# A change to a kernel

A Trainium2 kernel in raw Bass. Each change is traced through the code before it is run; then its result is given, and at the end why.

## The inputs

From the reference program:

~~~python
kernel_name = 'mk_lm_tower_d1_tok_ids512_r4_48e948'
~~~

The reference program's inputs, by name, type and shape:

~~~text
x: int32 [16, 512]
L0_tok_emb_table: float32 [16, 89]
L0_tok_proj_w: float32 [528, 39]
L0_tok_proj_b: float32 [39]
L0_attn_W_qkv: float32 [128, 384]
L0_attn_b_qkv: float32 [384]
L0_attn_W_out: float32 [128, 128]
L0_attn_b_out: float32 [128]
L0_ffn_router_w: float32 [128, 8]
L0_ffn_router_b: float32 [8]
L0_ffn_Wi: float32 [8, 128, 512]
L0_ffn_Wh: float32 [8, 128, 512]
L0_ffn_b: float32 [8, 512]
L0_ffn_Wo: float32 [8, 128, 128]
L0_ffn_bo: float32 [8, 128]
~~~

## The kernel

This version passes the check below. Parts that the changes do not touch are left out, as marked.

~~~python
import concourse.bass as bass
from collections import namedtuple
from concourse import mybir
from contextlib import ExitStack
def lm_tower_kernel(nc, x_ids, frame_ids, emb_table, proj_w, proj_b, w_qkv, b_qkv, w_out, b_out,
                    router_w, router_b, wi, wh, b_lstm, wo, bo,
                    dft, vocab_col, vocab_rows, frame_rows, ident_dram, head_ones, band, parity, expert_m8, out):
    f32, f16, bf16, i32 = mybir.dt.float32, mybir.dt.float16, mybir.dt.bfloat16, mybir.dt.int32
    u16 = mybir.dt.uint16
    ALU = mybir.AluOpType
    ACT = mybir.ActivationFunctionType
    X = mybir.AxisListType.X
    P = 128
    STEPS, SEQ = x_ids.shape
    VOCAB, D_EMB = 16, 89
    D = w_out.shape[0]
    D_ENC = D - D_EMB
    NFFT, NFREQ = dft.shape[0], dft.shape[2]
    NFR = SEQ // NFFT + 1
    HEADS, DH = 8, 16
    NW = 64
    TF = SEQ - NW
    CH = TF // NW
    PAD = 8
    QB = 16
    KB = QB + 2 * PAD
    NBLK = TF // QB
    HB = NBLK // 2
    E = wi.shape[0]
    K = 2
    TILES = SEQ // P
    EPS = 1e-5
    W_SCALE, V_SCALE = 2.0 ** 6, 2.0 ** 8
    UNSCALE = 1.0 / (W_SCALE * V_SCALE)
    I, F, G, O = 0, 1, 2, 3
    ORDER = (I, G, F, O)
    HI, LO = 0, 1
    NG = 4
    Q_SCALE = 2.0 ** 4
    SP_AT = dict(ids=-16, qbd=-3, vz=1, rows=25, wrow=28)
    PE_AT = dict(emb=-10, xT=-6, qkv=-5, summary=-2, window=0, feature=6, values=12, proj=15, projT=16, x2T=19,
                 logits=21, maskT=25)
    ACT_AT = dict(h=-10, xT=-6, qkv=-5, split=-4, summary=0, window=3, pr_hi=7, feature=8, proj=15, x2T=19,
                  choice=21, maskT=25)
    DVE_AT = dict(onehot=-14, moments=-9, xn=-8, pw=-4, q_lo=-4, kv_lo=-3, v_win=-2, w_max=-1, s_max=1, s_sub=2, w_sum=3,
                  w_out=4, s_sum=5, s_norm=6, f_max=7, p_lo=8, p_T=9, f_sum=10, f_part=10, attn=13,
                  moments2=16, xn2=17, x_lo=20, choice1=21, choice2=21, weights=22)
    EARLY = 16
    LAG = 16
    MASKS_AT = 26
    YT_AT, YBACK_AT, YADD_AT = 5, 6, 7
    WT0 = 64
    XM_AT = 30
    ENC0 = 32
    ctx = ExitStack()
    with ctx:
        def sb(name, shape, dt=f32):
            return ctx.enter_context(nc.sbuf_tensor(name, shape, dt))
        def pb(name, shape, dt=f32):
            return ctx.enter_context(nc.psum_tensor(name, shape, dt))
        def sem(name):
            return ctx.enter_context(nc.semaphore(name))
        wi_sb = sb("wi_sb", [P, E, 2, 4 * P], f16)
        wh_sb = sb("wh_sb", [P, E, 4 * P])
        wo_sb = sb("wo_sb", [P, E, P])
        bias_sb = sb("bias_sb", [P, E, 4])
        C = sb("C", [P, E, K * SEQ])
        H = sb("H", [P, E, K * SEQ])
# ... lines 69 to 75 left out
        roww = sb("roww", [P, 2, SEQ])
        z32 = sb("z32", [P, SEQ])
        rows = sb("rows", [P, SEQ])
        table = sb("table", [ENC0 + NFR, D])
# ... lines 80 to 106 left out
        state0 = sb("state0", [P, 3, E])
        yT_sb = attn[:, :]
        wqkv_sb = sb("wqkv_sb", [P, 3 * D])
        bqkv_sb = sb("bqkv_sb", [P, 3])
        wout_sb = sb("wout_sb", [P, D])
        rw_sb = sb("rw_sb", [P, E])
        rb_sb = sb("rb_sb", [P, E])
        bo_sb = sb("bo_sb", [P, D])
        bout_sb = sb("bout_sb", [P, 1])
        ident = sb("ident", [P, P])
        identb = sb("identb", [P, P], bf16)
        hones = sb("hones", [P, P])
        band_sb = sb("band_sb", [P, KB], f32)
# ... lines 120 to 125 left out
        gates = pb("gates", [P, 2, K * SEQ])
        yp = pb("yp", [P, SEQ])
        FB = pb("FB", [P, SEQ])
        FA = pb("FA", [P, 2, SEQ])
        Place = namedtuple("Place", "rows table h_sb stats mv veps rstd xn xnT qT kw kf vw vf prod ids ew red red2 red3 oW diag diag16 vwin pr prT vwj vp vp16 khl wred attn x32 lg m4 mkw mk_sel mk_swap mw mrow wT qz pr16 prT16 FA FB")
        def place(FA, FB, rows, table, h_sb, stats, mv, veps, rstd, xn, xnT, qT, kw, kf, vw, vf, prod, ew, red, red2, red3, oW,
                  diag, vwin, pr, wred, attn, m4):
# ... lines 133 to 135 left out
            lg = pr[:, 0:8 * TILES * E].rearrange("p (i t e) -> p i t e", i=8, t=TILES)
            mkw = pr[:, 256:256 + TILES * (WT0 + E)].rearrange("p (t e) -> p t e", t=TILES)
            mk_sel, mk_swap = mkw[:, :, 0:E], mkw[:, :, E:2 * E]
            mw = mkw[:, :, WT0:WT0 + E]
            mrow = ew[0:K * E, 0:SEQ // 2].bitcast(f16)
            wT = rows[WT0:WT0 + E, :]
            qz = pr[:, :].bitcast(f16).rearrange("p (j c q v) -> p j c q v", j=NBLK, c=2, v=2)
            pr16, prT16 = pair16(pr[:, :], NBLK * KB), pair16(prT[:, :], NBLK * KB)
# ... lines 144 to 148 left out
            diag16 = diag[:, :, :, :].rearrange("p j g d -> p (j g d)").bitcast(f16) \
                .rearrange("p (j m v) -> p j m v", j=NBLK, v=2)
            return Place(rows, table, h_sb, stats, mv, veps, rstd, xn, xnT, qT, kw, kf, vw, vf, prod, ids, ew, red, red2, red3, oW, diag, diag16, vwin, pr, prT, vwj, vp, vp16, khl, wred, attn, x32, lg, m4, mkw, mk_sel, mk_swap, mw, mrow, wT, qz, pr16, prT16, FA, FB)
        tokens = lambda ap: ap.rearrange("p (t d) -> p t d", t=TILES)
        small, few = C[:, 5, 0:SEQ], C[:, 6, 0:SEQ]
        rows0, table0 = Cx[:, 0:SEQ], Cx[0:ENC0 + NFR, SEQ:SEQ + D]
        diag0_flat = wh_sb[:, :, :].rearrange("p e n -> p (e n)")[:, 0:NBLK * NG * 2 * DH]
        kf0, vf0 = H[:, 3, 0:TF + 2 * PAD], H[:, 4, 0:TF + 2 * PAD]
        places = [
            place(gates[:, 0, :].rearrange("p (r n) -> p r n", r=2), gates[:, 1, 0:SEQ], rows0, table0, tokens(C[:, 4, 0:SEQ]),
                  few[:, 0:6 * TILES].rearrange("p (t a) -> p t a", t=TILES),
# ... lines 160 to 170 left out
        def gate_at(gate, e):
            return {I: e % 2, G: 2 + e % 2, F: 4, O: 5}[gate]
        TANH_C = gate_at(F, 0)
        NBJ = STEPS * NFR
# ... lines 175 to 177 left out
        VH, GP = VOCAB // 2, 64
# ... lines 179 to 189 left out
        SC = 384
        NSC = VH * NBJ // SC
        sq = [tmp[0:NP2, 0:2, b * SEQ:b * SEQ + SC] for b in range(2)]
        enc_dram = nc.dram_tensor("enc_scratch", (NBJ, D_ENC), f32, kind="Internal").ap()
        mask_dram = nc.dram_tensor("mask_scratch", (STEPS, K * E, SEQ), f16, kind="Internal").ap()
        mw_dram = nc.dram_tensor("mw_scratch", (STEPS, E, SEQ), f32, kind="Internal").ap()
# ... lines 196 to 237 left out
        s_row_in = [sem("s_row_in0"), sem("s_row_in1")]
        s_z = sem("s_z")
        s_wohalf = sem("s_wohalf")
        s_y = sem("s_y")
        s_yT = sem("s_yT")
        s_yback = sem("s_yback")
        s_yadd = sem("s_yadd")
        s_out = sem("s_out")
        names = """ids enc onehot emb hsb bnst bnag veps rstd xn xnTp xnT qp kp vp q k v qbd vwin vz
            pw sw mw dw ew rw iw ow owr ow_c pf sf mf df ef rf if_ uf S mS dS eS rS iS prT O of0
            khi vhi qhi qlo klo vlo pn phi plo cf attn projT projS proj h2 bnst2 bnag2 veps2 rstd2 xn2 x2p xhi x32 xlo lgp lg m1 eq1 ix1 im1 k1 l2 m2
            eq2 ix2 im2 k2 dd ed sd w0 w1 wa wb sel ne sw_ mwc mwp mrow wT mout wout ybo"""
        S = {n: sem("f_" + n) for n in names.split()}
        def is_zero(b):
            return isinstance(b, int) and b == 0
        def is_one(b):
            return isinstance(b, int) and b == 1
        def run_front(front, t, s):
            if s == -1:
                front(t, 0)
                if t - LAG >= -EARLY:
                    front(t - LAG, 1)
                return
            if s == 0 and t < LAG:
                front(t + NG * E - LAG, 1)
            if 0 < s < STEPS - 1:
                front(t, s + 1)
            if s + 2 < STEPS and t >= NG * E - EARLY:
                front(t - NG * E, s + 2)
        def run_steps(step):
            for s in range(STEPS):
                step(s, s % 2, s == 0, s == STEPS - 1)
        def gates_to(s, e, g):
            if s == 0:
                return e * (NG - 1) + (g + 1 if g < 2 else NG - 1)
            return E * (NG - 1) + ((s - 1) * E + e) * NG + g + 1
        def width(s):
            return SEQ if s in (0, STEPS - 1) else K * SEQ
        def copies_to(s, e):
            n, full = (s - 1) * E + e + 1, (STEPS - 2) * E
            return 16 * (K * min(n, full) + max(0, n - full))
        def row(ap):
            return ap.rearrange("(a n) -> a n", a=1)
        def col(ap):
            return ap.rearrange("(n a) -> n a", a=1)
        consts = [
            (wqkv_sb[:, :], w_qkv), (bqkv_sb[:, :], b_qkv), (wout_sb[:, :], w_out),
            (rw_sb[:, :], router_w), (rb_sb[:, :], row(router_b).to_broadcast([P, E])), (bo_sb[WT0:WT0 + E, :], bo),
            (bout_sb[:, :], col(b_out)), (ident[:, :], ident_dram), (hones[:, :], head_ones), (band_sb[:, :], band),
            (par_sb[:, :], parity), (m8_sb[:, :], expert_m8), (vcol[:, :], vocab_col),
            (bias_sb[:, :, :], b_lstm),
# ... lines 289 to 292 left out
        def _(sp):
            def load(dst, src, s):
                sp.dma_start(dst, src).then_inc(s, 16)
# ... lines 296 to 302 left out
            for dst, src in consts:
                load(dst, src, s_const)
            load(places[0].ids, x_ids[0:1, :].to_broadcast([VOCAB, SEQ]), S["ids"])
            load(wi_st.rearrange("p a (b n) -> p (a b) n", b=2), wi.rearrange("e i n -> i e n"), s_wi_load)
            sp.wait_ge(s_enc_sb, 2)
# ... lines 308 to 311 left out
            load(table[0:ENC0 + NFR, :], emb_table, s_wo_load)
            load(wo_sb[:, :, :], wo.rearrange("e i n -> i e n"), s_wo_load)
            sp.wait_ge(s_enc_out, 32)
            def front(t, b):
                B = places[min(b, 1)]
                if t == SP_AT["ids"] and b:
                    sp_ids(b)
                if t == SP_AT["qbd"]:
                    sp.wait_ge(S["qlo"], b + 1)
                    if b >= 2:
                        sp.wait_ge(S["O"], b)
                    else:
                        sp.wait_ge(s_zero, b + 1)
                        if b:
# ... lines 326 to 342 left out
                if t == SP_AT["wrow"]:
                    sp.wait_ge(S["wT"], b + 1)
                    if b:
                        sp.wait_ge(S["wout"], 16 * b)
                    load(mw_dram[b, :, :], B.wT, S["wout"])
            def sp_ids(b):
                B = places[min(b, 1)]
# ... lines 350 to 356 left out
                sp.wait_ge(s_enc_out, 32)
                load(B.ids, x_ids[bass.ds(b, 1), :].to_broadcast([VOCAB, SEQ]), S["ids"])
                load(B.table[ENC0:ENC0 + NFR, D_EMB:D],
                     enc_dram.rearrange("(b j) o -> b j o", j=NFR)[bass.ds(b, 1), :, :].rearrange("a j o -> (a j) o"),
                     S["enc"])
            def mask_in(s, e):
# ... lines 363 to 372 left out
                sp.dma_start(masks[:, e % 2, :, :], src.rearrange("(a k) t -> a k t", a=1)
                             .to_broadcast([P, K, SEQ])).then_inc(s_mask_in[e % 2], 16)
            def rows_in(s, e):
                if e == 0:
                    sp.wait_ge(S["wout"], (s + 1) * 16)
                n = s * E + e
                if n >= 2:
                    sp.wait_ge(s_z, n - 1)
                sp.dma_start(roww[:, e % 2, :], mw_dram[s, e:e + 1, :].to_broadcast([P, SEQ])) \
                    .then_inc(s_row_in[e % 2], 16)
            def copy_c(s, e):
                n = (s - 1) * E + e
                sp.wait_ge(s_c, n + 1)
                if n:
                    sp.wait_ge(s_c_swap, n)
                if s == 1:
                    sp.wait_ge(s_fill, 2 * E)
                    sp.wait_ge(S["ybo"], 1)
                    sp.wait_ge(S["wout"], 16)
                for k in range(width(s) // SEQ):
                    sp.dma_start(Cx[:, k * SEQ:(k + 1) * SEQ], C[:, e, (1 - k) * SEQ:(2 - k) * SEQ]).then_inc(s_c_copy, 16)
            def copy_h(s, e):
                n = (s - 1) * E + e
                sp.wait_ge(s_h, n + 1)
                if n:
                    sp.wait_ge(s_h_swap, n)
                if s == 1:
                    sp.wait_ge(s_fill, 2 * E)
                for k in range(width(s) // SEQ):
                    sp.dma_start(Hx[:, k * SEQ:(k + 1) * SEQ], H[:, e, (1 - k) * SEQ:(2 - k) * SEQ]).then_inc(s_h_copy, 16)
            def store(s, par):
                sp.wait_ge(s_yadd, s + 1)
                sp.wait_ge(s_enc_out, 32)
                sp.dma_start(out[bass.ds(s, 1), :, :].rearrange("a (t p) d -> p (a t) d", p=P),
                             h2[:, par, :, :]).then_inc(s_out, 16)
            def store_halves():
                s, n = STEPS - 1, TILES // 2
                for r in range(2):
                    sp.wait_ge(s_yadd, s + 1 + r)
                    sp.dma_start(out[s, r * n * P:(r + 1) * n * P, :].rearrange("(t p) d -> p t d", p=P),
                                 h2[:, s % 2, r * n:(r + 1) * n, :]).then_inc(s_out, 16)
            def step(s, par, first, last):
                for t in range(NG * E):
                    e, g = t // NG, t % NG
                    if t == 9 and not first:
                        store(s - 1, 1 - par)
                    run_front(front, t, s)
                    if g == 0 and e < E - 1 and not first:
                        copy_c(s, e + 1)
                    elif g == 0 and e == E - 1 and not last:
                        copy_c(s + 1, 0)
                    if g == 1 and e < E - 2:
                        mask_in(s, e + 2)
                    if g == 2 and e < E - 2 and not first:
                        copy_h(s, e + 2)
                    elif g == 2 and e >= E - 2 and not last:
                        copy_h(s + 1, e + 2 - E)
                    if t in (MASKS_AT, MASKS_AT + 1) and not last:
                        mask_in(s + 1, t - MASKS_AT)
                    if g == 3 and e < E - 1:
                        rows_in(s, e + 1)
                    elif g == 3 and not last:
                        rows_in(s + 1, 0)
# ... lines 436 to 444 left out
            store_halves()
            sp.wait_ge(s_out, 16 * (STEPS + 1))
        @block.tensor
        def _(pe):
            mm = nc.tensor.matmul
            def keep_busy(n):
                for _ in range(n):
                    mm(yp[:, :], zeros[:, 0:P], zeros[:, 0:SEQ], start=True, stop=True)
            zeros = xnT[:, :].bitcast(f16)
            pe.wait_ge(s_warm, 1)
            keep_busy(9)
            pe.wait_ge(s_dft_lo, 1)
            for c in range(NSC):
# ... lines 458 to 460 left out
                for r in range(2):
                    for g in range(2):
                        at = GP if g == 0 else 0
                        for v in (HI, LO):
                            last = mm(gates[0:NP2, c % 2, r * SEQ:r * SEQ + SC], dftz[:, v, r, at:at + NP2],
                                      onehot64[:, g * VH * NBJ + c * SC:g * VH * NBJ + (c + 1) * SC],
                                      start=(g == 0 and v == HI), stop=(g == 1 and v == LO))
# ... lines 468 to 471 left out
            for v in range(VH):
                last = mm(FA[0:D_ENC, 0, 0:NBJ], pw_sb[:, v * D_ENC:(v + 1) * D_ENC], mag[:, v * NBJ:(v + 1) * NBJ],
                          start=(v == 0), stop=(v == VH - 1))
            last.then_inc(s_encT, 1)
            pe.wait_ge(s_const, 16 * len(consts))
            pe.wait_ge(s_encT_sb, 1)
            for (c0, n, at) in ((0, P, 0), (P, NBJ - P, 64)):
                last = nc.tensor.transpose(FA[0:n, 1, at:at + D_ENC], encT[:, c0:c0 + n], ident[0:D_ENC, 0:D_ENC])
            last.then_inc(s_enc, 1)
            def front(t, b):
                B = places[min(b, 1)]
                b1 = b + 1
                if t == PE_AT["emb"]:
# ... lines 485 to 490 left out
                    for i in range(TILES):
                        last = mm(B.FA[:, 0, i * D:(i + 1) * D], B.rows[0:ENC0 + NFR, i * P:(i + 1) * P], B.table[:, :],
                                  start=True, stop=True)
                    last.then_inc(S["emb"], 1)
                if t == PE_AT["xT"]:
                    pe.wait_ge(S["xn"], b1)
                    pe.wait_ge(S["hsb"], b1)
                    for i in range(TILES):
                        last = nc.tensor.transpose(B.FA[:, 0, i * P:(i + 1) * P], B.xn[:, i, :], ident[:, :])
                    last.then_inc(S["xnTp"], 1)
                if t == PE_AT["qkv"]:
                    pe.wait_ge(S["xnT"], b1)
                    if b >= 2:
                        pe.wait_ge(S["mrow"], b)
                        pe.wait_ge(S["wT"], b)
                    for j, dst, s in ((0, B.FA[:, 0, :], "qp"), (1, B.FA[:, 1, :], "kp"), (2, B.FB[:, :], "vp")):
                        mm(dst, wqkv_sb[:, j * D:(j + 1) * D], B.xnT[:, :], start=True, stop=True).then_inc(S[s], 1)
                if t == PE_AT["summary"]:
                    pe.wait_ge(S["pw"], b1)
                    pe.wait_ge(S["v"], b1)
                    mm(B.FB[:, :], hones[:, :], B.prod[:, :], start=True, stop=True).then_inc(S["sw"], 1)
                if t == PE_AT["window"]:
                    pe.wait_ge(S["qbd"], 64 * b1)
                    pe.wait_ge(S["klo"], b1)
                    for r in range(2):
                        mm(B.FA[:, r, 0:HB * KB], identb[:, :],
                           bandb[:, :].rearrange("p (a k) -> p a k", a=1).to_broadcast([P, HB, KB]),
                           start=True, stop=False, skip_group_check=True)
                        for jj in range(HB):
                            j = r * HB + jj
                            for qv, kv in ((HI, HI), (HI, LO), (LO, HI)):
                                last = mm(B.FA[:, r, jj * KB:(jj + 1) * KB], B.diag16[:, j, :, qv],
                                          B.khl[:, kv, j * QB:j * QB + KB], start=False,
                                          stop=(jj == HB - 1 and qv == LO), skip_group_check=True)
                    last.then_inc(S["S"], 1)
                if t == PE_AT["feature"]:
                    pe.wait_ge(S["pf"], b1)
                    mm(B.FB[:, 0:TF], hones[:, :], B.prod[:, 0:TF], start=True, stop=True).then_inc(S["sf"], 1)
                if t == PE_AT["values"]:
                    pe.wait_ge(S["prT"], b1)
                    pe.wait_ge(S["vz"], 64 * b1)
                    for j in range(NBLK):
                        for vv, pv in ((HI, HI), (HI, LO), (LO, HI)):
                            last = mm(B.FA[:, j // HB, (j % HB) * KB:(j % HB + 1) * KB], B.diag16[:, j, :, vv],
                                      B.prT16[:, j * KB:(j + 1) * KB, pv], start=(vv == HI and pv == HI), stop=(vv == LO))
                    last.then_inc(S["O"], 1)
                if t == PE_AT["proj"]:
                    pe.wait_ge(S["attn"], b1)
                    mm(B.FA[:, 1, :], wout_sb[:, :], B.attn[:, :], start=True, stop=True).then_inc(S["projT"], 1)
                if t == PE_AT["projT"]:
                    pe.wait_ge(S["projS"], b1)
                    for i in range(TILES):
                        last = nc.tensor.transpose(B.FB[:, i * D:(i + 1) * D], B.xnT[:, i * P:(i + 1) * P], ident[:, :])
                    last.then_inc(S["proj"], 1)
                if t == PE_AT["x2T"]:
                    pe.wait_ge(S["xn2"], b1)
                    for i in range(TILES):
                        last = nc.tensor.transpose(B.FB[:, i * P:(i + 1) * P], B.xn[:, i, :], ident[:, :])
                    last.then_inc(S["x2p"], 1)
                if t == PE_AT["logits"]:
                    pe.wait_ge(S["x32"], b1)
                    pe.wait_ge(S["attn"], b1)
                    for i in range(TILES):
                        last = mm(B.FA[:, 1, i * E:(i + 1) * E], B.x32[:, i * P:(i + 1) * P], rw_sb[:, :], start=True, stop=True)
                    last.then_inc(S["lgp"], 1)
                if t == PE_AT["maskT"]:
                    pe.wait_ge(S["mwc"], b1)
                    pe.wait_ge(S["xlo"], b1)
                    for i in range(TILES):
                        last = nc.tensor.transpose(B.FB[0:WT0 + E, i * P:(i + 1) * P], B.mkw[:, i, :], ident[:, :])
                    last.then_inc(S["mwp"], 1)
            def unit_gate(s, e, g, first):
                gate = ORDER[g]
                n = gates_to(s, e, g)
                slot = (n - 1) % 2
                if n > 2:
                    pe.wait_ge(s_tanh, n - 2)
                if g == 0:
                    pe.wait_ge(s_xm, s * E + e + 1)
                    if not first:
                        pe.wait_ge(s_h_swap, s * E + e - E + 1)
                rows_of = slice(gate * P, (gate + 1) * P)
                fed, other = gates[:, slot, 0:SEQ], gates[:, slot, SEQ:2 * SEQ]
                for wpart, vpart in ((HI, HI), (HI, LO), (LO, HI)):
                    last = mm(fed, wi_sb[:, e, wpart, rows_of], xm[:, e % 2, vpart, :],
                              start=(wpart == HI and vpart == HI), stop=(first and wpart == LO))
                if not first:
                    last = mm(fed, wh_sb[:, e, rows_of], H[:, e, 0:SEQ], start=False, stop=True)
                if width(s) > SEQ:
                    last = mm(other, wh_sb[:, e, rows_of], H[:, e, SEQ:2 * SEQ], start=True, stop=True)
                last.then_inc(s_gate, 1)
            def unit_y(s, e):
                pe.wait_ge(s_z, s * E + e + 1)
                mm(yp[:, :], wo_sb[:, e, :], z32[:, :], start=False, stop=(e == (E - 3 if s == STEPS - 1 else E - 1))).then_inc(s_y, 1)
            def y_bias(s):
                pe.wait_ge(S["wT"], s + 1)
                if s:
                    pe.wait_ge(s_yadd, s)
                mm(yp[:, :], bo_sb[WT0:WT0 + E, :], places[min(s, 1)].wT, start=True, stop=False).then_inc(S["ybo"], 1)
            y_at = lambda i: FA[:, 2 * i // TILES, i % (TILES // 2) * P:(i % (TILES // 2) + 1) * P]
            def y_rows_zero():
                nil = identb[0:1, P // 2:P].rearrange("p (a k) -> p a k", a=1).to_broadcast([1, TILES, P // 2])
                for r in range(2):
                    mm(FA[:, r, 0:SEQ // 2], identb[0:1, :], nil, start=True, stop=False, skip_group_check=True)
            def y_rows(e, i, w, stop):
                return mm(y_at(i), w[:, i * P:(i + 1) * P], wo_sb[:, e, :],
                          start=False, stop=stop, skip_group_check=True)
            def y_rows_last():
                for r in range(2):
                    pe.wait_ge(s_z, STEPS * E + r)
                    for i in range(r * TILES // 2, (r + 1) * TILES // 2):
                        last = y_rows(E - 1, i, H[:, E - 1, 0:SEQ], i % (TILES // 2) == TILES // 2 - 1)
                    last.then_inc(s_yback, 1)
            def y_back(s):
                pe.wait_ge(s_yT, s + 1)
                for i in range(TILES):
                    last = nc.tensor.transpose(yp[:, i * P:(i + 1) * P], yT_sb[:, i * P:(i + 1) * P], ident[:, :])
                last.then_inc(s_yback, 1)
            def step(s, par, first, last):
                if s == 1:
                    pe.wait_ge(s_wh, 3)
                for t in range(NG * E):
                    e, g = t // NG, t % NG
                    if not first or ORDER[g] != F:
                        unit_gate(s, e, g, first)
                    if g == 1 and e == 2:
                        y_bias(s)
                        unit_y(s, 0)
                    if g == 0 and e > 2:
                        unit_y(s, e - 2)
                    elif g == 0 and e < 2 and not first:
                        unit_y(s - 1, e - 2 + E)
                    if t == YBACK_AT and not first:
                        y_back(s - 1)
                    run_front(front, t, s)
            pe.wait_ge(s_const, 16 * len(consts))
            pe.wait_ge(s_pad, 1)
            pe.wait_ge(s_prep, 3)
            def busy_ones(n):
                for _ in range(n):
                    mm(yp[:, :], identb[:, :], identb[:, :].rearrange("p (a k) -> p a k", a=1)
                       .to_broadcast([P, TILES, P]), start=True, stop=True)
            BUSY = {PE_AT["emb"]: 14, PE_AT["qkv"]: 3, PE_AT["summary"]: 18, PE_AT["window"]: 19,
                    PE_AT["feature"]: 12, PE_AT["values"]: 3, PE_AT["projT"]: 15, PE_AT["logits"]: 11,
                    PE_AT["maskT"]: 11, PE_AT["emb"] + NG * E: 13}
            busy_ones(5)
            for t in range(-EARLY, NG * E):
                run_front(front, t, -1)
                busy_ones(BUSY.get(t, 0))
            pe.wait_ge(s_wlo, 3)
            pe.wait_ge(s_wohalf, 1)
            run_steps(step)
            y_rows_zero()
            pe.wait_ge(s_z, STEPS * E - 1)
            for i in range(TILES):
                y_rows(E - 2, i, z32, False)
            pe.wait_ge(s_yT, STEPS)
            for i in range(TILES):
                mm(y_at(i), yT_sb[:, i * P:(i + 1) * P], ident[:, :],
                   start=False, stop=False, skip_group_check=True)
            y_rows_last()
        @block.scalar
        def _(act):
            A = nc.scalar.activation
            act.dma_start(dft_sb, dft.rearrange("n c f -> n (c f)")).then_inc(s_dft_in, 16)
            act.wait_ge(s_pad, 1)
            A(red[:, 0:1], kf[:, 0:1], ACT.Sqrt)
            act.wait_ge(s_dft_in, 16)
            act.wait_ge(s_dz, 1)
            A(dftz[:, HI, :, GP:NP2], dft_sb.rearrange("n (r f) -> n r f", r=2), ACT.Copy, scale=V_SCALE).then_inc(s_dft_hi, 1)
            for c in range(NSC):
                act.wait_ge(s_dft, 2 * c + 2)
                if c >= 2:
                    act.wait_ge(s_msq, c - 1)
                for r in range(2):
                    A(sq[c % 2][:, r, :], gates[0:NP2, c % 2, r * SEQ:r * SEQ + SC], ACT.Square,
                      scale=1.0 / V_SCALE).then_inc(s_sq, 1)
            act.wait_ge(s_msq, NSC)
            A(mag, mag, ACT.Sqrt).then_inc(s_mag, 1)
            def front(t, b):
                B = places[min(b, 1)]
                b1 = b + 1
                if t == ACT_AT["h"]:
                    act.wait_ge(S["emb"], b1)
                    if b >= 2:
                        act.wait_ge(S["h2"], b)
                    A(B.h_sb[:, :, :].rearrange("p t d -> p (t d)"), B.FA[:, 0, :], ACT.Copy).then_inc(S["hsb"], 1)
                if t == ACT_AT["xT"]:
                    act.wait_ge(S["xnTp"], b1)
                    A(B.xnT[:, :], B.FA[:, 0, :], ACT.Copy).then_inc(S["xnT"], 1)
                if t == ACT_AT["qkv"]:
                    act.wait_ge(s_prep, 3)
                    act.wait_ge(S["qp"], b1)
                    if b >= 2:
                        act.wait_ge(S["S"], b)
                    A(B.qT[:, :], B.FA[:, 0, :], ACT.Identity, bias=bqkv_sb[:, 0:1], scale=DH ** -0.5).then_inc(S["q"], 1)
                    act.wait_ge(S["q"], b1)
                    if b >= 2:
                        act.wait_ge(S["mwp"], b)
                    for c in range(2):
                        last = A(B.qz[:, :, c, :, HI], B.qT[:, NW:SEQ].rearrange("p (j q) -> p j q", q=QB), ACT.Copy,
                                 scale=parq[:, c:c + 1])
                    last.then_inc(S["qhi"], 1)
                    act.wait_ge(S["kp"], b1)
                    A(B.kw[:, :], B.FA[:, 1, 0:NW], ACT.Identity, bias=bqkv_sb[:, 1:2])
                    A(B.kf[:, PAD:PAD + TF], B.FA[:, 1, NW:SEQ], ACT.Identity, bias=bqkv_sb[:, 1:2]).then_inc(S["k"], 1)
                    act.wait_ge(S["vp"], b1)
                    A(B.vw[:, :], B.FB[:, 0:NW], ACT.Identity, bias=bqkv_sb[:, 2:3])
                    A(B.vf[:, PAD:PAD + TF], B.FB[:, NW:SEQ], ACT.Identity, bias=bqkv_sb[:, 2:3]).then_inc(S["v"], 1)
                if t == ACT_AT["split"]:
# ... lines 701 to 706 left out
                if t == ACT_AT["summary"]:
                    act.wait_ge(S["dw"], b1)
                    A(B.ew[:, :], B.prod[:, :], ACT.Exp).then_inc(S["ew"], 1)
                if t == ACT_AT["window"]:
                    act.wait_ge(S["dS"], b1)
                    A(B.pr[:, :], B.pr[:, :], ACT.Exp, scale=1.0 / (Q_SCALE * Q_SCALE)).then_inc(S["eS"], 1)
                if t == ACT_AT["pr_hi"]:
                    act.wait_ge(S["pn"], b1)
                    A(B.pr16[:, :, HI], B.vwin[:, :], ACT.Copy, scale=V_SCALE).then_inc(S["phi"], 1)
                if t == ACT_AT["feature"]:
                    act.wait_ge(S["df"], b1)
                    A(B.ew[:, 0:TF], B.prod[:, 0:TF], ACT.Exp).then_inc(S["ef"], 1)
                if t == ACT_AT["proj"]:
                    act.wait_ge(S["projT"], b1)
                    A(B.xnT[:, :], B.FA[:, 1, :], ACT.Identity, bias=bout_sb[:, 0:1]).then_inc(S["projS"], 1)
                if t == ACT_AT["x2T"]:
                    act.wait_ge(S["x2p"], b1)
                    A(B.x32[:, :], B.FB[:, :], ACT.Copy).then_inc(S["x32"], 1)
                    A(xs[:, b % 2, HI, :], B.FB[:, :], ACT.Copy, scale=V_SCALE).then_inc(S["xhi"], 1)
                if t == ACT_AT["choice"]:
                    act.wait_ge(S["dd"], b1)
                    A(B.m4[:, 6, :], B.m4[:, 5, :], ACT.Exp).then_inc(S["ed"], 1)
                if t == ACT_AT["maskT"]:
                    act.wait_ge(S["mwp"], b1)
                    if b >= 2:
                        act.wait_ge(S["mout"], 16 * b)
                    A(B.mrow[:, :], B.FB[0:K * E, :], ACT.Copy).then_inc(S["mrow"], 1)
                    if b >= 2:
                        act.wait_ge(S["wout"], 16 * b)
                        act.wait_ge(S["ybo"], b)
                    A(B.wT, B.FB[WT0:WT0 + E, :], ACT.Copy).then_inc(S["wT"], 1)
            def gate_tanh(s, e, g, first):
                gate = ORDER[g]
                n = gates_to(s, e, g)
                act.wait_ge(s_gate, n)
                m = s * E + e
                if gate == F and m >= 1:
                    act.wait_ge(s_h, m)
                elif gate == O and m >= 1:
                    act.wait_ge(s_h, m)
                elif m >= 2:
                    act.wait_ge(s_c, m - 1)
                A(tmp[:, gate_at(gate, e), 0:width(s)], gates[:, (n - 1) % 2, 0:width(s)], ACT.Tanh, bias=bias_sb[:, e, gate:gate + 1],
                  scale=UNSCALE).then_inc(s_tanh, 1)
            def cell_tanh(s, e):
                act.wait_ge(s_c, s * E + e + 1)
                if s == 0 and e:
                    act.wait_ge(s_h, e)
                A(tmp[:, TANH_C, 0:width(s)], C[:, e, 0:width(s)], ACT.Tanh, scale=0.5).then_inc(s_tc, 1)
            def y_out(s):
                act.wait_ge(s_y, (s + 1) * E if s < STEPS - 1 else (s + 1) * E - 2)
                A(yT_sb, yp[:, :], ACT.Copy).then_inc(s_yT, 1)
            def step(s, par, first, last):
                for t in range(NG * E):
                    e, g = t // NG, t % NG
                    if not first or ORDER[g] != F:
                        gate_tanh(s, e, g, first)
                    if t == YT_AT and not first:
                        y_out(s - 1)
                    if last and e == E - 1 and g == 0:
                        y_out(s)
                    if g == 3:
                        cell_tanh(s, e)
                    run_front(front, t, s)
            def split_wi_hi():
                act.wait_ge(s_wi_load, 16)
                v = wi_st.rearrange("p a (b n) -> p (a b) n", b=2)
                for c0, c1, half in ((0, 2, 0.5), (2, 3, 1.0), (3, 4, 0.5)):
                    A(wi_sb[:, :, HI, c0 * P:c1 * P], v[:, :, c0 * P:c1 * P], ACT.Copy,
                      scale=W_SCALE * half).then_inc(s_whi, 1)
            def fill_other(dst, i):
                for e in range(E):
                    A(dst[:, e, SEQ:2 * SEQ], state0[:, i, e:e + 1].to_broadcast([P, SEQ]), ACT.Copy).then_inc(s_fill, 1)
            def scale_wh():
                act.wait_ge(s_wh_load, 16)
                for c0, c1, half in ((0, 2, 0.5), (2, 3, 1.0), (3, 4, 0.5)):
                    A(wh_sb[:, :, c0 * P:c1 * P], wh_sb[:, :, c0 * P:c1 * P], ACT.Copy,
                      scale=W_SCALE * V_SCALE * 0.5 * half).then_inc(s_wh, 1)
            act.wait_ge(s_pw_in, 48)
            act.wait_ge(s_encT, 1)
            A(encT, FA[0:D_ENC, 0, 0:NBJ], ACT.Identity, bias=pbias).then_inc(s_encT_sb, 1)
            act.wait_ge(s_enc, 1)
            A(encA, FA[:, 1, 0:D_ENC], ACT.Copy).then_inc(s_enc_sb, 1)
            A(encB, FA[0:NBJ - P, 1, 64:64 + D_ENC], ACT.Copy).then_inc(s_enc_sb, 1)
            act.wait_ge(s_const, 16 * len(consts))
            for t in range(-EARLY, NG * E):
                run_front(front, t, -1)
                if t == ACT_AT["h"]:
                    split_wi_hi()
                    A(bias_t[:, :, :], bias_sb[:, :, :], ACT.Tanh).then_inc(s_state0, 1)
                if t == ACT_AT["summary"]:
                    act.wait_ge(s_state0, 2)
                    A(state0[:, 1, :], state0[:, 0, :], ACT.Tanh, scale=0.5).then_inc(s_state0, 1)
                if t == ACT_AT["maskT"]:
                    scale_wh()
                if t == ACT_AT["window"]:
                    act.wait_ge(s_wlo, 3)
                    fill_other(C, 0)
                if t == ACT_AT["feature"]:
                    act.wait_ge(s_state0, 4)
                    fill_other(H, 2)
            run_steps(step)
        @block.vector
        def _(dve):
            V = nc.vector
            TT, TS, STT = V.tensor_tensor, V.tensor_scalar, V.scalar_tensor_tensor
            V.memset(dftz_flat, 0.0).then_inc(s_dz, 1)
            V.memset(xnT[:, :], 0.0).then_inc(s_warm, 1)
            V.memset(pw_sb[32:GP, :], 0.0).then_inc(s_dz, 1)
            dve.wait_ge(s_stft_in, 32)
            for v0, v1 in ((0, 3), (3, 6), (6, 8)):
                for g in range(2):
                    a, n = g * VH + v0, v1 - v0
                    TT(onehot64[:, a * NBJ:(a + n) * NBJ].rearrange("p (v n) -> p v n", n=NBJ),
                       fid.rearrange("p (a n) -> p a n", a=1).to_broadcast([NFFT, n, NBJ]),
                       vrow[:, a:a + n].rearrange("p (v a) -> p v a", a=1).to_broadcast([NFFT, n, NBJ]),
                       ALU.is_equal).then_inc(s_oh64, 1)
                if v0 == 0:
# ... lines 825 to 830 left out
            dve.wait_ge(s_const, 16 * len(consts))
            V.tensor_copy(identb[:, :], ident[:, :]).then_inc(s_prep, 1)
            V.tensor_copy(bandb[:, :], band_sb[:, :]).then_inc(s_prep, 1)
            TS(bqkv_sb[:, 0:1], bqkv_sb[:, 0:1], DH ** -0.5, None, ALU.mult)
# ... lines 835 to 837 left out
            def split_wi_lo():
                v = wi_st.rearrange("p a (b n) -> p (a b) n", b=2)
                for n, (c0, c1, half) in enumerate(((0, 2, 0.5), (2, 3, 1.0), (3, 4, 0.5))):
                    dve.wait_ge(s_whi, n + 1)
                    STT(out=wi_sb[:, :, LO, c0 * P:c1 * P], in0=v[:, :, c0 * P:c1 * P], scalar=W_SCALE * half,
                        in1=wi_sb[:, :, HI, c0 * P:c1 * P], op0=ALU.mult, op1=ALU.subtract).then_inc(s_wlo, 1)
            def wait(name, n):
                dve.wait_ge(S[name], n)
            def norm_stats(stats, src, names):
                for i in range(TILES):
                    last = V.bn_stats(stats[:, i, :], src(i))
                last.then_inc(S[names[0]], 1)
                return last
            def c3(ap, n):
                return ap.rearrange("p (n c) -> p n c", n=n)
            def bc(ap, n, c):
                return ap.rearrange("p (n a) -> p n a", a=1).to_broadcast([P, n, c])
            def front(t, b, q):
                B = places[min(b, 1)]
# ... lines 857 to 932 left out
                if t == DVE_AT["s_sub"]:
                    wait("mS", b1)
                    s4 = B.FA[:, :, 0:HB * KB].rearrange("p r (j k) -> p r j k", k=KB)
                    TT(B.pr[:, :].rearrange("p (r j k) -> p r j k", r=2, k=KB), s4,
                       B.wred[:, 0, :].rearrange("p (r j a) -> p r j a", r=2, a=1).to_broadcast([P, 2, HB, KB]),
                       ALU.subtract).then_inc(S["dS"], 1)
                if t == DVE_AT["f_max"]:
# ... lines 940 to 1005 left out
                M = lambda i: B.m4[:, i, :]
                Mb = lambda i: B.m4[:, i, :].rearrange("p (t a) -> p t a", a=1).to_broadcast([P, TILES, E])
                e8 = m8_sb[:, :].rearrange("p (a e) -> p a e", a=1).to_broadcast([P, TILES, E])
                if t == DVE_AT["choice1"]:
                    wait("lgp", b1)
                    TT(L, B.FA[:, 1, 0:TILES * E].rearrange("p (t e) -> p t e", e=E),
                       rb_sb[:, :].rearrange("p (a e) -> p a e", a=1).to_broadcast([P, TILES, E]), ALU.add).then_inc(S["lg"], 1)
                    wait("lg", b1)
                    V.tensor_reduce(M(0), L, axis=X, op=ALU.max).then_inc(S["m1"], 1)
# ... lines 1015 to 1058 left out
            def masked_input(s, e, par, xfirst):
                dve.wait_ge(s_mask_in[e % 2], s * (16 * E // 2) + 16 * (e // 2 + 1))
                if e == 0:
                    dve.wait_ge(S["xlo"], s + 1)
                if not xfirst:
                    n = s * E + e - 2
                    dve.wait_ge(s_gate, gates_to(n // E, n % E, NG - 1))
                mv_ = masks[:, e % 2, 0:1, :].to_broadcast([P, 2, SEQ])
                TT(xm[:, e % 2, :, :], xs[:, par, :, :], mv_, ALU.mult).then_inc(s_xm, 1)
            halves = lambda ap: ap.rearrange("p (k t) -> p k t", t=SEQ)
            def swap_h(s, e):
                dve.wait_ge(s_h_copy, copies_to(s, e))
                w = width(s)
                V.copy_predicated(halves(H[:, e, 0:w]), masks[:, e % 2, 1:2, :].to_broadcast([P, w // SEQ, SEQ]).bitcast(u16),
                                  halves(Hx[:, 0:w])).then_inc(s_h_swap, 1)
            def swap_c(s, e):
                dve.wait_ge(s_c_copy, copies_to(s, e))
                w = width(s)
                V.copy_predicated(halves(C[:, e, 0:w]), masks[:, e % 2, 1:2, :].to_broadcast([P, w // SEQ, SEQ]).bitcast(u16),
                                  halves(Cx[:, 0:w])).then_inc(s_c_swap, 1)
            def hidden(s, e):
                dve.wait_ge(s_tc, s * E + e + 1)
                dve.wait_ge(s_tanh, gates_to(s, e, 3))
                w = width(s)
                STT(out=H[:, e, 0:w], in0=tmp[:, gate_at(O, e), 0:w], scalar=1.0, in1=tmp[:, TANH_C, 0:w],
                    op0=ALU.add, op1=ALU.mult).then_inc(s_h, 1)
            def input_part(s, e, first):
                dve.wait_ge(s_tanh, gates_to(s, e, 1))
                at_i, at_g = tmp[:, gate_at(I, e), 0:width(s)], tmp[:, gate_at(G, e), 0:width(s)]
                if first:
                    STT(out=C[:, e, 0:SEQ], in0=at_i, scalar=1.0, in1=at_g,
                        op0=ALU.add, op1=ALU.mult).then_inc(s_c, 1)
                    return
                STT(out=at_i, in0=at_i, scalar=1.0, in1=at_g,
                    op0=ALU.add, op1=ALU.mult).then_inc(s_u, 1)
            def cell(s, e):
                dve.wait_ge(s_tanh, gates_to(s, e, 2))
                dve.wait_ge(s_c_swap, s * E + e - E + 1)
                w = width(s)
                at_f = tmp[:, gate_at(F, e), 0:w]
                STT(out=at_f, in0=at_f, scalar=1.0, in1=C[:, e, 0:w],
                    op0=ALU.add, op1=ALU.mult).then_inc(s_v, 1)
                dve.wait_ge(s_v, s * E + e - E + 1)
                dve.wait_ge(s_u, s * E + e - E + 1)
                STT(out=C[:, e, 0:w], in0=at_f, scalar=0.5, in1=tmp[:, gate_at(I, e), 0:w],
                    op0=ALU.mult, op1=ALU.add).then_inc(s_c, 1)
            def chosen(s, e):
                n = s * E + e
                dve.wait_ge(s_row_in[e % 2], 16 * (s * (E // 2) + e // 2 + 1))
                dve.wait_ge(s_h, n + 1)
                if n:
                    dve.wait_ge(s_y, n)
                TT(z32[:, :], H[:, e, 0:SEQ], roww[:, e % 2, :], ALU.mult).then_inc(s_z, 1)
            def chosen_last():
                s, e = STEPS - 1, E - 1
                half = [slice(r * SEQ // 2, (r + 1) * SEQ // 2) for r in range(2)]
                dve.wait_ge(s_row_in[e % 2], 16 * (s * (E // 2) + e // 2 + 1))
                dve.wait_ge(s_tanh, gates_to(s, e, 3))
                for r in range(2):
                    STT(out=H[:, e, half[r]], in0=tmp[:, gate_at(O, e), half[r]], scalar=1.0, in1=roww[:, e % 2, half[r]],
                        op0=ALU.add, op1=ALU.mult).then_inc(s_h, 1)
                    if r == 0:
                        dve.wait_ge(s_tc, STEPS * E)
                    dve.wait_ge(s_h, STEPS * E + r)
                    TT(H[:, e, half[r]], H[:, e, half[r]], tmp[:, TANH_C, half[r]], ALU.mult).then_inc(s_z, 1)
            def add_rows():
                s, n = STEPS - 1, TILES // 2
                for r in range(2):
                    dve.wait_ge(s_yback, s + 1 + r)
                    flat = h2[:, s % 2, r * n:(r + 1) * n, :].rearrange("p t d -> p (t d)")
                    TT(flat, flat, FA[:, r, 0:n * P], ALU.add).then_inc(s_yadd, 1)
            def add_y(s, par):
                dve.wait_ge(s_yback, s + 1)
                dve.wait_ge(S["h2"], s + 1)
                flat = h2[:, par, :, :].rearrange("p t d -> p (t d)")
                TT(flat, flat, yp[:, :], ALU.add).then_inc(s_yadd, 1)
            def step(s, par, first, last):
                for t in range(NG * E):
                    e, g = t // NG, t % NG
                    if g == 0 and e:
                        hidden(s, e - 1)
                    elif g == 0 and not first:
                        hidden(s - 1, E - 1)
                    if g == 1 and e < E - 1:
                        masked_input(s, e + 1, par, first and e == 0)
                    if g == 1 and e < E - 1 and not first:
                        swap_h(s, e + 1)
                    if t == XM_AT and not last:
                        masked_input(s + 1, 0, 1 - par, False)
                        swap_h(s + 1, 0)
                    if t == YADD_AT and not first:
                        add_y(s - 1, 1 - par)
                    if g == 3 and e < E - 1 and not first:
                        swap_c(s, e + 1)
                    elif g == 3 and e == E - 1 and not last:
                        swap_c(s + 1, 0)
                    if g == 2 and e:
                        chosen(s, e - 1)
                    elif g == 2 and not first:
                        chosen(s - 1, E - 1)
                    run_front(lambda u, b: front(u, b, b % 2), t, s)
                    if g == 1:
                        input_part(s, e, first)
                    if g == 2 and not first:
                        cell(s, e)
            dve.wait_ge(s_pad, 1)
            V.memset(lab[:, :, :], 0.0)
            for t in range(-EARLY, NG * E):
# ... lines 1167 to 1176 left out
                if t == DVE_AT["moments2"]:
                    dve.wait_ge(s_wo_load, 48)
                    TS(wo_sb[:, :, :], wo_sb[:, :, :], 0.5, None, ALU.mult).then_inc(s_wohalf, 1)
            masked_input(0, 0, 0, True)
            run_steps(step)
            chosen_last()
            add_rows()
        @block.gpsimd
        def _(pool):
            G_ = nc.gpsimd
            for side in (kf0, vf0):
                G_.memset(side[:, 0:PAD], 0.0)
                G_.memset(side[:, PAD + TF:], 0.0)
            G_.memset(kf[:, 0:PAD], 0.0)
            G_.memset(kf[:, PAD + TF:], 0.0)
            G_.memset(vf[:, 0:PAD], 0.0)
            G_.memset(vf[:, PAD + TF:], 0.0)
            G_.memset(mhalf[:, :], -0.5).then_inc(s_pad, 1)
            pool.wait_ge(s_msq, NSC)
            G_.memset(diag0_flat, 0.0).then_inc(s_zero, 1)
            pool.wait_ge(s_dft, 2 * NSC)
            pool.wait_ge(s_enc, 1)
            pool.wait_ge(S["onehot"], 1)
            G_.memset(diag_flat, 0.0).then_inc(s_zero, 1)
            def front(t, b):
                B = places[min(b, 1)]
                b1 = b + 1
                for at, ve, rs in (("moments", "veps", "rstd"), ("moments2", "veps2", "rstd2")):
                    if t == DVE_AT[at]:
                        pool.wait_ge(S[ve], b1)
                        G_.tensor_tensor(B.rstd[:, :], B.veps[:, :], mhalf[:, :], ALU.pow).then_inc(S[rs], 1)
            def step(s, par, first, last):
                for t in range(NG * E):
                    run_front(front, t, s)
            pool.wait_ge(s_zero, 2)
            for t in range(-EARLY, NG * E):
                run_front(front, t, -1)
            run_steps(step)
def kernel(**inputs):
# ... lines 1216 to 1220 left out
    STEPS, SEQ = ids.shape
    NFFT, VOCAB, ENC0, D_EMB, D = 64, 16, 32, 89, 128
    NFR, NFREQ, P, DH, PAD, QB, E = SEQ // NFFT + 1, NFFT // 2 + 1, 128, 16, 8, 16, 8
    pos = np.arange(NFR)[None, :] * NFFT + np.arange(NFFT)[:, None] - NFFT // 2
    pos = np.abs(pos)
    pos = np.where(pos > SEQ - 1, 2 * (SEQ - 1) - pos, pos)
    frames = np.ascontiguousarray(ids[:, pos].transpose(1, 0, 2).reshape(NFFT, STEPS * NFR))
    n = np.arange(NFFT)
    window = 0.5 - 0.5 * np.cos(2.0 * np.pi * n / NFFT)
# ... lines 1230 to 1238 left out
    data = {
# ... lines 1240 to 1248 left out
        "vocab_rows": np.tile(np.arange(VOCAB, dtype=np.float32), (NFFT, 1)),
        "frame_rows": frame_rows,
        "ident": np.eye(P, dtype=np.float32),
        "head_ones": (head[:, None] == head[None, :]).astype(np.float32),
        "band": np.where(inside, 0.0, -1.0e30).astype(np.float32),
        "parity": (np.stack([head % 2 == 0, head % 2 == 1], axis=1) * 2.0 ** -12).astype(np.float32),
        "expert_m8": np.tile(np.arange(E, dtype=np.float32) - E, (P, 1)),
    }
    nc = bacc.Bacc("TRN2", target_bir_lowering=False, num_devices=1)
    arrays, args = {}, []
    for name, a in data.items():
        a = np.ascontiguousarray(a)
        arrays["in_" + name] = a
        args.append(nc.dram_tensor("in_" + name, a.shape, mb.dt.from_np(a.dtype), kind="ExternalInput").ap())
    args.append(nc.dram_tensor("out_dram", (STEPS, SEQ, D), mb.dt.float32, kind="ExternalOutput").ap())
    lm_tower_kernel(nc, *args)
    r = run(nc, [arrays], core_ids=[0])
    return r.results[0]["out_dram"]
~~~

## The check

Each version is built for the chip and then run in the instruction-level simulator with its race detector on. The run must end, and the outputs must be finite and agree with the reference within bounds. A version can fail by a data race, a semaphore race, a deadlock, NaN or inf, wrong values, a read of memory that it has not written, or a refusal by the build. The simulator fills memory that was never written with NaN and refuses most reads of bytes that still belong to an earlier tile.

## Change 1, to the kernel above

~~~diff
--- before.py
+++ after.py
@@ -581,9 +581,21 @@
                 last.then_inc(s_gate, 1)
             def unit_y(s, e):
                 pe.wait_ge(s_z, s * E + e + 1)
-                mm(yp[:, :], wo_sb[:, e, :], z32[:, :], start=False, stop=(e == (E - 3 if s == STEPS - 1 else E - 1))).then_inc(s_y, 1)
+                if s == STEPS - 1:
+                    for i in range(TILES):
+                        last = y_rows(e, i, z32, False)
+                    last.then_inc(s_y, 1)
+                    return
+                mm(yp[:, :], wo_sb[:, e, :], z32[:, :], start=False, stop=(e == E - 1)).then_inc(s_y, 1)
             def y_bias(s):
                 pe.wait_ge(S["wT"], s + 1)
+                if s == STEPS - 1:
+                    y_rows_zero()
+                    for i in range(TILES):
+                        last = mm(y_at(i), places[1].wT[:, i * P:(i + 1) * P], bo_sb[WT0:WT0 + E, :],
+                                  start=False, stop=False, skip_group_check=True)
+                    last.then_inc(S["ybo"], 1)
+                    return
                 if s:
                     pe.wait_ge(s_yadd, s)
                 mm(yp[:, :], bo_sb[WT0:WT0 + E, :], places[min(s, 1)].wT, start=True, stop=False).then_inc(S["ybo"], 1)
@@ -640,14 +652,7 @@
             pe.wait_ge(s_wlo, 3)
             pe.wait_ge(s_wohalf, 1)
             run_steps(step)
-            y_rows_zero()
-            pe.wait_ge(s_z, STEPS * E - 1)
-            for i in range(TILES):
-                y_rows(E - 2, i, z32, False)
-            pe.wait_ge(s_yT, STEPS)
-            for i in range(TILES):
-                mm(y_at(i), yT_sb[:, i * P:(i + 1) * P], ident[:, :],
-                   start=False, stop=False, skip_group_check=True)
+            unit_y(STEPS - 1, E - 2)
             y_rows_last()
         @block.scalar
         def _(act):
@@ -754,7 +759,7 @@
                     act.wait_ge(s_h, e)
                 A(tmp[:, TANH_C, 0:width(s)], C[:, e, 0:width(s)], ACT.Tanh, scale=0.5).then_inc(s_tc, 1)
             def y_out(s):
-                act.wait_ge(s_y, (s + 1) * E if s < STEPS - 1 else (s + 1) * E - 2)
+                act.wait_ge(s_y, (s + 1) * E)
                 A(yT_sb, yp[:, :], ACT.Copy).then_inc(s_yT, 1)
             def step(s, par, first, last):
                 for t in range(NG * E):
@@ -763,8 +768,6 @@
                         gate_tanh(s, e, g, first)
                     if t == YT_AT and not first:
                         y_out(s - 1)
-                    if last and e == E - 1 and g == 0:
-                        y_out(s)
                     if g == 3:
                         cell_tanh(s, e)
                     run_front(front, t, s)
~~~

### Trace

1. The hunks, in order.
- `unit_y`: for `s == STEPS - 1`, TILES matmuls `y_rows(e, i, z32, False)` go into `y_at(i)` (FA banks 0 and 1) and the last one increments `s_y`. Other steps still write `yp`, with `stop` at `e == E - 1`.
- `y_bias`: for the last step it issues `y_rows_zero()` and four bias matmuls into `y_at(i)`, then increments `S["ybo"]`. It returns before `pe.wait_ge(s_yadd, s)`.
- PE tail: `y_rows_zero`, the `E - 2` rows, the wait on `s_yT` and the `yT_sb` matmuls are replaced by `unit_y(STEPS - 1, E - 2)`.
- `y_out`: waits for `s_y >= (s + 1) * E` in every case.
- ACT `step`: the last step's `y_out(s)` is removed.

2. Numbers and layout. SEQ = 512, TILES = 4, E = 8, NG * E = 32. Let L = STEPS - 1. `FA` is [128, 2, 512] fp32, one 2 KiB bank per row. `y_at(i)` gives bank 0 columns 0:128 and 128:256 for i = 0, 1, and the same columns of bank 1 for i = 2, 3. `y_rows_zero` writes `FA[:, r, 0:256]` from `nil`, of shape [1, 4, 64]. These 256 elements are zero because row 0 of the identity is zero in columns 64:128.

3. Are the new bias matmuls legal? The stationary operand `wT[:, i*128:(i+1)*128]` is [8, 128] on partitions 64..71. The moving operand `bo_sb[64:72, :]` is [8, 128] on the same partitions, fp32, in SBUF. The output [128, 128] is token by feature, the layout `add_rows` adds to `h2`. The Trainium skill's page "TensorE: Matmul & The Clock Gate" requires the row tile to match the operands' start partition, and both operands start at 64. The operands are legal. `wT` is written by ACT at `maskT` before `S["wT"]`, which `y_bias` waits on at L + 1.

4. Can two row tiles write one bank at once? `y_rows_zero` has K = 1 at partition 0, so row tile 0. The bias matmuls follow it directly at row tile 64 and accumulate into the same banks and columns, with no wait between them. The Trainium skill's page "PSUM — Partial Sum Buffer" states that different row tiles may not write one bank at the same time, that software must order them, and that the chip raises a collision. Before the change, `y_rows_zero` was followed by `pe.wait_ge(s_z, ...)` and full 128-row matmuls. The pairing of tile 0 with tile 64 is new and no semaphore separates them. Matmuls do start and complete in program order, but tiles on different row groups overlap in time. This is a possible bank conflict at t = 9 of step L.

5. Is FA free at t = 9 of step L? `run_front` runs `front(t, s + 1)` only for `0 < s < STEPS - 1`, and `front(t - 32, s + 2)` only for `s + 2 < STEPS`. No front work therefore runs in step L, and the last front (b = L) ends in step L - 1. Its last printed FA readers are:
- ACT `proj`, reading `FA[:, 1, :]`, which PE waits on through `S["projS"]` at `projT`;
- DVE `choice1`, reading `FA[:, 1, 0:32]`, which increments `lg`. The `wait("lg")` chain leads to `mwc`, which PE waits on at `maskT` before `mwp`, and `S["wT"]` follows from that;
- DVE `attn`, reading the values output, which PE waits on through `S["attn"]`.
The middle of the DVE front is left out, so the link from `lg` to `mwc` is only partly printed. The printed waits put all these readers before `y_bias(L)`.

6. Does the skipped `pe.wait_ge(s_yadd, s)` matter for `yp`? In step L, `yp` is written by `unit_y(L-1, 6)` at t = 0 and `unit_y(L-1, 7)` at t = 4, then by `y_back(L-1)` at t = 6 after `s_yT >= L`. DVE reads it in `add_y(L-1)` at t = 7. PE writes `yp` no more after that, so `yp` needs no wait.

7. Did that wait carry anything else? `add_rows` reads and writes `h2[:, L % 2]`, written by front L in step L - 1 on DVE. That write precedes `xn2`, which PE waited on, so `s_yback` still covers it. `add_y(L-1)` uses the other parity. `store_halves` waits on `s_yadd >= L + 1 + r`. Both `add_y(L-1)` and `add_rows` increment `s_yadd` from DVE. `add_y(L-1)` completes in queue order before `chosen(L, 0)` at t = 6? It does not: t = 6 comes before t = 7. It does precede `chosen(L, 1)` at t = 10, whose `s_z` PE waits on before `s_yback` reaches L + 1. The increments stay ordered.

8. The count of `s_y`. Step L gives `unit_y(L, 0)` at t = 9, `unit_y(L, 1..5)` at t = 12..28, and now `unit_y(L, 6)` in the tail, each one increment. `chosen(s, e)` waits for `s_y >= n` before overwriting `z32`. `chosen(L, 1)` at t = 10 needs 8L + 1, given by the last of four matmuls that complete in order. `chosen(L, 6)` at DVE t = 30 needs 8L + 6, given by `unit_y(L, 5)` at PE t = 28. The tail waits `s_z >= 8L + 7 = STEPS * E - 1`, equal to the removed wait. No wait is left unmet.

9. `y_out` and `s_yT`. `y_out` now runs only for s ≤ L - 1 with `(s + 1) * 8`, as before. Nothing waits for `s_yT >= STEPS` any more, and `y_back(L-1)` needs only L. `s_yback` goes L, then L + 1 and L + 2 from `y_rows_last`, matching `add_rows`. The removed `yT_sb` write has no reader left.

10. Accumulation. `y_rows_zero` uses `start=True` once per bank, clearing that bank's bits on all four quadrants and setting them on columns 0:256. All later writes use `start=False`. The `start=True` matmuls in between target the `gates` banks, and zero regions are per bank. The sum is bias plus experts 0..5 (t = 9..28), expert 6 (tail) and expert 7 (`y_rows_last`, with `stop`), the same terms as before in transposed form. No engine reads FA until `s_yback >= L + 1`. At that point DVE reads bank 0 while PE writes bank 1, which are different banks.

11. Neighbours of the bias matmuls on the far side. `unit_y(L, 0)` follows after `pe.wait_ge(s_z, 8L + 1)`, with full 128-row matmuls into the same banks. These use all row groups, so they share rows 64..95 with the bias tile. The original `y_bias` already had this sequence on `yp`. The concern there is smaller than in step 4, where the two tiles are disjoint.

12. Weighing. The counts, the operand rules, the initialisation and the values all close. One place stays open: row tile 0 (`y_rows_zero`) is followed with no wait by row tile 64 (the bias) into FA banks 0 and 1. The zero write to bank 1 is issued just before the bias write to bank 0, so bank 0's pair has one matmul between its two writes and bank 1's pair has two. Nothing but queue order separates them, and queue order is stated to be insufficient across row tiles. The forecast is a PSUM bank conflict reported as a race in the last step. A pass is the alternative if in-order matmul completion is accepted as ordering.

Verdict before the run: it fails with a data race (chance of passing: 50 in 100).

### Result

The version failed with a data race.

~~~text
PsumBankConflict: PSUM bank conflict (core 0): PE WRITE(FA) and the earlier PE WRITE(FA) both use PSUM bank 6, partitions 0-31, and nothing orders them: the earlier instruction is PE instruction #5921 and engine PE is only synchronized with PE instructions through #5912. PSUM collision: two Tensor Engine matmuls from different row tiles (stationary operands at SBUF partitions 0 and 64, tiling mode 32x128) write the same PSUM bank quadrant (partitions 0-127 and 0-127) without ordering. The PE array runs different row tiles of one tiling mode concurrently; on trn2 this is NRT error 1004 (PSUM_COLLISION) at 4 or more fp32 columns per matmul and silently wrong sums at 1-2 columns.
Prior Instruction I-9646 :  PE Matmult wait:S[f_wT]>=16 out=[dt.float32@FA_set:[[1024, 128], [1, 256]]] in=[dt.bfloat16@identb_set+64:[[128, 1], [0, 4], [1, 64]], dt.bfloat16@identb_set:[[128, 1], [1, 128]]] start_tensor_calc=True stop_tensor_calc=False tile_size=(32, 128) tile_position=(0, 0) 
Current Instruction I-9648 :  PE Matmult out=[dt.float32@FA_set:[[1024, 128], [1, 128]]] in=[dt.float32@bo_sb_set+8192:[[128, 8], [1, 128]], dt.float32@rows_set+32768:[[512, 8], [1, 128]]] start_tensor_calc=False stop_tensor_calc=False tile_size=(32, 128) tile_position=(64, 0) 
~~~

## Trying a fix

Step 4 found it: in FA's bank 6, I-9646 is `y_rows_zero` on `identb` at `tile_position=(0, 0)`, and I-9648 the bias matmul at `(64, 0)`. Both must use one row tile; the bias operands are fixed at partition 64, so the zero matmul moves there.

~~~diff
--- before.py
+++ after.py
@@ -602,7 +602,7 @@
             y_at = lambda i: FA[:, 2 * i // TILES, i % (TILES // 2) * P:(i % (TILES // 2) + 1) * P]
             def y_rows_zero():
-                nil = identb[0:1, P // 2:P].rearrange("p (a k) -> p a k", a=1).to_broadcast([1, TILES, P // 2])
+                nil = identb[WT0:WT0 + 1, 0:P // 2].rearrange("p (a k) -> p a k", a=1).to_broadcast([1, TILES, P // 2])
                 for r in range(2):
-                    mm(FA[:, r, 0:SEQ // 2], identb[0:1, :], nil, start=True, stop=False, skip_group_check=True)
+                    mm(FA[:, r, 0:SEQ // 2], identb[WT0:WT0 + 1, :], nil, start=True, stop=False, skip_group_check=True)
             def y_rows(e, i, w, stop):
                 return mm(y_at(i), w[:, i * P:(i + 1) * P], wo_sb[:, e, :],
~~~

Row 64 of the identity is zero in columns 0:64, so the product stays zero while both matmuls sit at row tile 64, where queue order suffices. No count or space changes. The remaining risk is a second fault behind the first: the full-row `unit_y` after the bias, though `yp` already had that sequence, or an earlier FA reader whose ordering rests on left-out lines. A pass is much more likely. Chance of passing: 90 in 100.

The patched version passed the check.

The run confirms the cause and the patch; the patched version was not run on a chip. The patch cures the fault: zeroing and bias share a row tile, so queue order suffices, and it adds no wait and gives up no part of the change. "Both must use one row tile" is too strong, since a semaphore wait between them would also order them.

## Why change 1 failed

Different row tiles of one tiling mode may not write one bank quadrant at the same time, and queue order does not separate them; the Trainium skill's page "PSUM — Partial Sum Buffer" gives the rule and measures error 1004 from 4 fp32 columns up, so these matmuls of 256 and 128 columns can collide on a chip too (not run). In the passing kernel 128-row `y_rows` matmuls followed `y_rows_zero()`, so no second 32-row tile met it.

The trace in hindsight. Step 4 decided it, with the right pair and rule. Step 12's doubt is settled: in-order completion does not order different row tiles of one tiling mode that write the same PSUM bank quadrant. Step 11's smaller concern, bias followed by 128-row matmuls, stands in the patched version and was not reported; the chip case is not run.

Step 7 first asked whether `add_y(L-1)` precedes `chosen(L, 0)` and corrected itself on the spot. Step 5 rested partly on the left-out DVE front, from `lg` to `mwc`, as it said. It also lists the DVE `attn` read among the printed FA readers, which is false, since those lines are left out; only PE's wait on `S["attn"]` is printed. Step 7's claim that the `h2` write precedes `xn2` rests on left-out lines too, which it did not say.

To carry over. When a change leaves only queue order between two matmuls with few contraction rows, of one tiling mode, that write the same PSUM bank quadrant, adjacent or not, compare the start partitions of their operands: different row tiles need a wait or an explicit drain between them, a common row tile or separate banks.
